# A change to a kernel

A Trainium2 kernel in raw Bass. Each change is traced through the code before it is run; then its result is given, and at the end why.

## The inputs

From the reference program:

~~~python
kernel_name = 'mk_vit_tower_d1_tok_img768_r4_2c705b'
~~~

The reference program's inputs, by name, type and shape:

~~~text
x: float32 [32, 3, 96, 96]
L0_tok_W1: float32 [768, 768]
L0_tok_b1: float32 [768]
L0_tok_W2: float32 [768, 192]
L0_tok_b2: float32 [192]
L0_attn_W_qkv: float32 [192, 4608]
L0_attn_b_qkv: float32 [4608]
L0_attn_W_proj: float32 [1536, 192]
L0_attn_b_proj: float32 [192]
L0_ffn_gate_weight: float32 [16, 192]
L0_ffn_Wg: float32 [16, 768, 192]
L0_ffn_Wu: float32 [16, 768, 192]
L0_ffn_Wd: float32 [16, 192, 768]
L0_ffn_Ws_g: float32 [384, 192]
L0_ffn_Ws_u: float32 [384, 192]
L0_ffn_Ws_d: float32 [192, 384]
~~~

## The kernel

This version passes the check below. Parts that the changes do not touch are left out, as marked.

~~~python
from contextlib import ExitStack
import concourse.bass as bass
import concourse.mybir as mybir
F32 = mybir.dt.float32
F32R = mybir.dt.float32r
BF16 = mybir.dt.bfloat16
U32 = mybir.dt.uint32
ACT = mybir.ActivationFunctionType
ALU = mybir.AluOpType
AX = mybir.AxisListType
IMAGES, SEQ, D = 32, 36, 192
N = IMAGES * SEQ
PATCH = 16
IN_DIM = 3 * PATCH * PATCH
HID = 768
HEADS = 8
QKV = HEADS * D
E, F_EXP, TOP_K, F_SH = 16, 768, 2, 384
CAP = N * TOP_K // E
EPS = 1e-5
G = 288
NG = N // G
T = 96
NT = G // T
KI = IN_DIM // 128
KH = HID // 128
DM, DR = 128, D - 128
PAIR = 72
BP = 4
NB = G // 9 // BP
BW = BP * PAIR
NQK = 24
HC = CAP // 2
KF = F_EXP // 128
KS = F_SH // 128
ROUNDS = CAP // 8
LN_LINKS = 13
QP = 2 * QKV + QKV
WC = 768
NQC = 2 * QKV // WC
XC = KI // 2
NA = N // 2
ds = bass.ds
def wait(eng, sem, value):
    if not isinstance(value, int) or value > 0:
        eng.wait_ge(sem, value)
class Chain:
    def __init__(self, eng, sem, start=0):
        self.eng, self.sem, self.n, self.off = eng, sem, start, 0
    def __call__(self, ins):
        self.n += 1
        ins.then_inc(self.sem, 1)
        self.eng.wait_ge(self.sem, self.off + self.n)
    def loop(self, turn, per):
        self.n, self.per, self.off = 0, per, turn * per
    def end(self):
        assert self.n == self.per, (self.n, self.per)
def in_parts(pe, out, x, w, start, stop, w_stationary=False):
    (xh, xl, xs), (wh, wl, whh, wrl) = x, w
    passes = [(xh, wh), (xl, wh), (xh, wl), (xs, whh), (xs[0:DR], wrl)]
    for n, (a, b) in enumerate(passes):
        a, b = (b, a) if w_stationary else (a, b)
        ins = pe.matmul(out, a, b, start=(start and n == 0), stop=(stop and n == len(passes) - 1))
    return ins
class Pick:
    def __init__(self, dve, scores, tops, topi, s_top):
        self.dve, self.scores, self.tops, self.topi, self.s_top, self.n = dve, scores, tops, topi, s_top, 0
    def steps(self, count):
        dve = self.dve
        for n in range(self.n, self.n + count):
            rs8 = slice(8 * (n // 3), 8 * (n // 3) + 8)
            if n % 3 == 0:
                ins = dve.max(self.tops[:, rs8], self.scores)
            elif n % 3 == 1:
                ins = dve.max_index(self.topi[:, rs8], self.tops[:, rs8], self.scores)
            else:
                ins = dve.match_replace(self.scores, self.tops[:, rs8], self.scores, -1.0)
            ins.then_inc(self.s_top, 1)
            dve.wait_ge(self.s_top, n + 1)
        self.n += count
# ... lines 81 to 101 left out
LN_LINKS = 6
OWNER = "AAAAAAAADADADADADADADADA" + "AD"
RING = len(OWNER)
RING_BANKS = [2, 3, 4, 5]
SCORE_BANKS = [2, 3, 0]
NSB = len(SCORE_BANKS)
PICKS_2 = [0, 0, 3, 3, 3, 3, 3, 6]
PICKS_3 = [3, 3, 3, 3, 3, 3, 3, 0]
AHEAD = 2
def owned(who, i):
    return OWNER[:i].count(who)
def vit_moe_kernel(nc, xT, W1, b1, W2, b2, Wqp, bqk, Wv, bv, bp, blocks, gateT, Wgu, Wd, Wsgu, Wsd, out):
    with ExitStack() as ctx:
        def sb(name, shape, dt=F32):
            return ctx.enter_context(nc.sbuf_tensor(name, shape, dt))
        def sem(name):
            return ctx.enter_context(nc.semaphore(name))
        out_rows = out.rearrange("a b c -> (a b) c")
        v_dram = nc.dram_tensor("v_scratch", [N, QKV], F32, kind="Internal").ap()
        x3_dram = nc.dram_tensor("x3_scratch", [N, D], F32, kind="Internal").ap()
# ... lines 122 to 134 left out
        B = [ctx.enter_context(nc.psum_tensor(f"bank{i}", [128, 512], F32)) for i in range(6)]
        ps67 = ctx.enter_context(nc.psum_tensor("bank67", [128, 1024], F32))
# ... lines 137 to 148 left out
        s_rexp = sem("s_rexp")
        s_sc = sem("s_sc")
        s_rone = sem("s_rone")
        s_topA = sem("s_topA")
# ... lines 153 to 159 left out
        def sb(name, shape, dt=F32):
            return attn.enter_context(nc.sbuf_tensor(name, shape, dt))
# ... lines 162 to 171 left out
        def logits(pe, out, ts):
            pe.matmul(out, gm[:, :], x3Tm[:, ts], start=True, stop=False)
            return pe.matmul(out, gr[:, :], x3Tr[:, ts], start=False, stop=True)
        def load_raw(sp, c):
            cs = ds(c * WC, WC)
            wait(sp, s_spm, c)
            sp.dma_start(raw[0][:, 0:WC], Wqp[0:DM, cs]).then_inc(s_rawm, 16)
            wait(sp, s_spr, c)
            sp.dma_start(raw[1][0:DR, 0:WC], Wqp[DM:D, cs]).then_inc(s_rawr, 16)
            sp.dma_start(raw[1][DR:128, 0:WC], Wqp[DM:D, cs]).then_inc(s_rawr, 16)
        def high_parts(act, c, parts, at):
            cs = ds(at * WC, WC)
            act.wait_ge(s_rawm, 16 * c + 16)
            act.activation(parts[0][:, cs], raw[0][:, 0:WC], ACT.Copy).then_inc(s_him, 1)
            act.wait_ge(s_rawr, 32 * c + 32)
            act.activation(parts[2][:, cs], raw[1][:, 0:WC], ACT.Copy).then_inc(s_hir, 1)
        def low_main(pool, c, parts, at):
            cs = ds(at * WC, WC)
            pool.wait_ge(s_him, c + 1)
            pool.tensor_tensor(parts[1][:, cs], raw[0][:, 0:WC], parts[0][:, cs].bitcast(F32),
                               ALU.subtract).then_inc(s_spm, 1)
        def low_rest(pool, c, parts, at):
            cs = ds(at * WC, WC)
            pool.wait_ge(s_hir, c + 1)
            pool.tensor_tensor(parts[3][:, cs], raw[1][0:DR, 0:WC], parts[2][0:DR, cs].bitcast(F32),
                               ALU.subtract).then_inc(s_spr, 1)
        with ExitStack() as st:
            def sb(name, shape, dt=F32):
                return st.enter_context(nc.sbuf_tensor(name, shape, dt))
            def sem(name):
                return st.enter_context(nc.semaphore(name))
# ... lines 203 to 253 left out
                def load_x(g):
                    sp.dma_start(xraw[:, :, :], xT[g]).then_inc(s_x, 16)
# ... lines 256 to 279 left out
                def stores(g):
                    for t in range(NT):
                        sp.wait_ge(s_vsb, g * 9 + 3 * t + 3)
                        sp.dma_start(v_dram[ds(g * G + t * T, T), :], vtok[0:T, t, :]).then_inc(s_vout[t], 16)
# ... lines 284 to 303 left out
                def copies(g):
                    pool.wait_ge(s_x2d, g * 2 + 2)
                    for o, i in ((x2h, x2gh), (x2l, x2gl), (x2s, x2gs)):
                        pool.tensor_copy(o[:, ds(g * G, G)], i[:, :]).then_inc(s_x2T, 1)
                def x_low(g):
                    for c in range(2):
                        ks = slice(c * XC, (c + 1) * XC)
                        pool.wait_ge(s_xh, 2 * g + c + 1)
                        pool.tensor_tensor(xl[:, ks, :], xraw[:, ks, :], xh[:, ks, :].bitcast(F32),
                                           ALU.subtract).then_inc(s_xl, 1)
# ... lines 314 to 324 left out
            def _(pe):
                def tok1(g):
                    for m in range(KH):
                        if isinstance(g, int) and g == 0:
                            pe.wait_ge(s_w1l, m + 1)
                        elif m == 0:
# ... lines 331 to 333 left out
                        for n, (w, x, k) in enumerate(parts):
                            if isinstance(g, int) and g == 0 and m == 0 and n % (3 * XC) == 0:
                                pe.wait_ge(s_xl0, k // XC + 1)
                            ins = pe.matmul(B[m % 2][:, 0:G], w[:, m, k, :], x[:, k, :],
                                            start=(n == 0), stop=(n == len(parts) - 1))
                        ins.then_inc(s_tok1, 1)
                def tok2(g):
                    pe.wait_ge(s_hT, g * KH + KH)
                    wait(pe, s_hsum, g)
                    for t in range(NT):
                        for k in range(KH):
                            ins = pe.matmul(tok_ps[:, t, :], hT[:, k, t * T:(t + 1) * T], w2[:, k, :],
                                            start=(k == 0), stop=(k == KH - 1))
                    ins.then_inc(s_tok2, 1)
# ... lines 348 to 382 left out
                def hidden(g, m):
                    act.wait_ge(s_tok1, g * KH + m + 1)
                    act.activation(hT[:, m, :], B[m % 2][:, 0:G], ACT.Relu, bias=b1s[:, m:m + 1]).then_inc(s_hT, 1)
                def root(g):
                    act.wait_ge(s_var, g + 1)
                    act.activation(std[:, :], ve[:, :], ACT.Sqrt).then_inc(s_std, 1)
                def turned(g):
                    act.wait_ge(s_x2ps, g + 1)
                    wait(act, s_x2T, g * 3)
                    act.activation(x2gh[:, :], B[2][:, 0:G], ACT.Copy).then_inc(s_x2a, 1)
                    act.activation(x2gs[0:DR, :], B[3][0:DR, 0:G], ACT.Copy).then_inc(s_x2a, 1)
                def x_high(g):
                    act.wait_ge(s_x, 16 * g + 16)
                    for c in range(2):
                        ks = slice(c * XC, (c + 1) * XC)
                        act.activation(xh[:, ks, :], xraw[:, ks, :], ACT.Copy).then_inc(s_xh, 1)
                def w1_high(m):
                    act.wait_ge(s_w1[m], 16)
                    act.activation(w1h[:, m, :, :], w1[:, m, :, :], ACT.Copy).then_inc(s_w1h, 1)
                def turn(g):
                    hidden(g + 1, 0)
                    root(g)
                    for m in range(1, KH):
                        hidden(g + 1, m)
                        if m == 3:
                            high_parts(act, g, qk_parts, g)
                    turned(g)
# ... lines 410 to 484 left out
        def items(g):
            return g * RING - 2 if not isinstance(g, int) or g > 0 else 0
        def sigmoid(dve, g, e):
            dve.wait_ge(s_rexp, g + 1)
            dve.tensor_scalar(e, e, 1.0, None, ALU.add).then_inc(s_rone, 1)
            dve.wait_ge(s_rone, g + 1)
            dve.reciprocal(e, e).then_inc(s_sc, 1)
        def close(dve, link, g):
            link.loop(g, LN_LINKS + 1)
            dve.wait_ge(s_proj, g + 1)
            if not isinstance(g, int) or g > 0:
                dve.wait_ge(s_qk, items(g) + RING)
                dve.wait_ge(s_x3out, g * NT * 16)
            dve.tensor_tensor(hsum[:, 0:2, :], B[1][0:T, 0:512].rearrange("p (t c) -> p t c", t=2)[:, :, 0:D],
                              bps[:, None, :].broadcast_to([T, 2, D]), ALU.add)
            dve.tensor_tensor(hsum[:, 2, :], proj_ps[2], bps[:, :], ALU.add).then_inc(s_hsum, 1)
            dve.wait_ge(s_hsum, g + 1)
            hg = h_all[:, ds(g * NT, NT), :]
            link(dve.tensor_tensor(hg, hg, hsum[:, :, :], ALU.add))
            layer_norm(dve, link, lambda t: h_all[:, ds(g * NT + t, 1), :].rearrange("p a d -> p (a d)"),
                       ln, g, s_var, s_std, s_xtok, spare)
            link.end()
        with ExitStack() as st:
            def sb(name, shape, dt=F32):
                return st.enter_context(nc.sbuf_tensor(name, shape, dt))
            def sem(name):
                return st.enter_context(nc.semaphore(name))
# ... lines 512 to 547 left out
            def evacuated(who, g, i):
                before = g * owned(who, RING) - 1 if not isinstance(g, int) or g > 0 else 0
                return before + owned(who, i)
            def bank(i):
                return B[RING_BANKS[i % 4]]
            @block.sync
            def _(sp):
                def load_v(g):
                    wait(sp, s_o, g * NB)
                    sp.dma_start(vp[:, :, :], v_dram[ds(g * G, G), :].rearrange(
                        "(n t) (j d) -> (t j) n d", t=9, j=HEADS)).then_inc(s_vin, 16)
                def store_x3(g):
                    sp.wait_ge(s_xtok, g * NT + NT)
                    for t in range(NT):
                        sp.dma_start(x3_dram[ds(g * G + t * T, T), :], xtok[:, t, :]).then_inc(s_x3out, 16)
# ... lines 563 to 569 left out
            def _(pe):
                def ring_free(g, i):
                    if i >= 4:
                        who = OWNER[i - 4]
                        pe.wait_ge(s_qka if who == "A" else s_qkd, evacuated(who, g, i - 3))
                def x3_turn(g, at):
                    pe.wait_ge(s_xtok, g * NT + NT)
                    ring_free(g + 1, at)
                    ring_free(g + 1, at + 1)
                    for t in range(NT):
                        ins = pe.transpose(bank(at)[:, t * T:(t + 1) * T], xtok[:, t, 0:DM], ident[0:T, 0:T])
                    ins.then_inc(s_qk, 1)
                    for t in range(NT):
                        ins = pe.transpose(bank(at + 1)[0:DR, t * T:(t + 1) * T], xtok[:, t, DM:D], ident[0:T, 0:T])
                    ins.then_inc(s_qk, 1)
                def scores(g, b):
                    if b >= NSB:
                        pe.wait_ge(s_sub, g * NB + b - NSB + 1)
                    for p in range(BP):
                        o = B[SCORE_BANKS[b % NSB]][0:PAIR, p * PAIR:(p + 1) * PAIR]
                        ts = slice((b * BP + p) * 9, (b * BP + p + 1) * 9)
                        pe.matmul(o, blkb[:, 0:PAIR], blkb[:, PAIR:2 * PAIR], start=True, stop=False)
                        pe.matmul(o, qm[:, ts, :].rearrange("p t j -> p (t j)"),
                                  km[:, ts, :].rearrange("p t j -> p (t j)"), start=False, stop=False)
                        ins = pe.matmul(o, qr[:, ts, :].rearrange("p t j -> p (t j)"),
                                        kr[:, ts, :].rearrange("p t j -> p (t j)"), start=False, stop=True)
                    ins.then_inc(s_e, 1)
                def turn_probs(g, b):
                    pe.wait_ge(s_prob, g * NB + b + 1)
                    if not isinstance(g, int) or g or b >= 2:
                        pe.wait_ge(s_atsb, g * NB + b - 1)
                    for p in range(BP):
                        ins = pe.transpose(B[4 + b % 2][0:PAIR, p * PAIR:(p + 1) * PAIR], pr[:, b % 4, p, :],
                                           ident[0:PAIR, 0:PAIR])
                    ins.then_inc(s_at, 1)
                def weigh(g, b):
                    pe.wait_ge(s_atsb, g * NB + b + 1)
                    if not isinstance(g, int) or g or b:
                        pe.wait_ge(s_ol, 2 * (g * NB + b))
                    for p in range(BP):
                        cs = slice(p * PAIR, (p + 1) * PAIR)
                        pe.matmul(B[6][:, cs], vp[:, b * BP + p, 0:DM], pt[:, b % 2, cs], start=True, stop=True)
                        ins = pe.matmul(B[7][0:DR, cs], vp[:, b * BP + p, DM:D], pt[:, b % 2, cs],
                                        start=True, stop=True)
                    ins.then_inc(s_o, 1)
                def project(g, t, batches, j0, j1):
                    pe.wait_ge(s_ol, 2 * (g * NB + batches))
                    ts = slice(t * T, (t + 1) * T)
                    for j in range(j0, j1):
                        cs = slice(j * D, (j + 1) * D)
                        ins = in_parts(pe, proj_ps[t], (oh[:, ts, j], ol[:, ts, j], os_[:, ts, j]),
                                       (ph[:, cs], pl[:, cs], phh[:, cs], prl[:, cs]), j == 0, j == HEADS - 1)
                    return ins
                def group(g):
                    first = isinstance(g, int)
                    for i in range(NQK):
                        ring_free(g, i)
                        cs, ts = slice(i * 128, (i + 1) * 128), ds(g * G, G)
                        in_parts(pe, bank(i)[:, 0:G], (x2h[:, ts], x2l[:, ts], x2s[:, ts]),
                                 (wh[:, cs], wl[:, cs], whh[:, cs], wrl[:, cs]), True, True, w_stationary=True).then_inc(s_qk, 1)
                    if not first:
                        x3_turn(g - 1, NQK)
                    last = NQK if first else RING
                    pe.wait_ge(s_qka, evacuated("A", g, last))
                    pe.wait_ge(s_qkd, evacuated("D", g, last))
                    pe.wait_ge(s_vin, g * 16 + 16)
                    for b in range(AHEAD):
                        scores(g, b)
                    for b in range(NB):
                        if b == 1 and not first:
                            pe.wait_ge(s_hsum, g)
                        if b + AHEAD < NB:
                            scores(g, b + AHEAD)
                        if b == 1 and not first:
                            logits(pe, B[1][:, 0:G], ds((g - 1) * G, G)).then_inc(s_rps, 1)
                        if b == NB - 2:
                            if first:
                                pe.wait_ge(s_spm, NQC + 2)
                                pe.wait_ge(s_spr, NQC + 2)
                            else:
                                pe.wait_ge(s_rexp, g)
                            project(g, 0, 3, 0, HEADS // 2)
                        if b == NB - 1:
                            project(g, 0, 3, HEADS // 2, HEADS)
                        turn_probs(g, b)
                        if b >= 1:
                            weigh(g, b - 1)
                    project(g, 1, 6, 0, HEADS // 2)
                    weigh(g, NB - 1)
                    project(g, 1, 6, HEADS // 2, HEADS)
                    project(g, 2, NB, 0, HEADS).then_inc(s_proj, 1)
                pe.wait_ge(s_watt, 5 * 16)
                pe.wait_ge(s_blk, 1)
                group(0)
                with pe.Fori(1, NG) as g:
                    group(g)
            def part(o, b):
                return o[:, b * 36:(b + 1) * 36, :].rearrange("p t j -> p (t j)")
            def ring_item(eng, g, i, evac):
                eng.wait_ge(s_qk, items(g) + i + 1)
                m, r = (qm, qr) if i < NQK // 2 else (km, kr)
                p, w = (i % 12) // 3, i % 3
                wait(eng, s_e, g * NB)
                if w < 2:
                    return evac(m[:, :, 2 * p + w], bank(i)[:, 0:G], bqks[:, i:i + 1])
                evac(r[:, :, 2 * p], bank(i)[0:DR, 0:G], bqks[0:DR, i:i + 1])
                return evac(r[:, :, 2 * p + 1], bank(i)[DR:128, 0:G], bqks[DR:128, i:i + 1])
            @block.scalar
            def _(act):
                def evac(o, i, bias):
                    return act.activation(o, i, ACT.Identity, bias=bias)
                def root(g):
                    act.wait_ge(s_var, g + 1)
                    act.activation(std[:, :], ve[:, :], ACT.Sqrt).then_inc(s_std, 1)
                def x3_main(g, at):
                    act.wait_ge(s_qk, items(g + 1) + at + 1)
                    act.activation(x3Tm[:, ds(g * G, G)], bank(at)[:, 0:G], ACT.Copy).then_inc(s_qka, 1)
                def exps(g, b):
                    act.wait_ge(s_sub, g * NB + b + 1)
                    act.activation(pr[:, b % 4, :, :], pr[:, b % 4, :, :], ACT.Exp).then_inc(s_exp, 1)
                def output(g, b):
                    act.wait_ge(s_o, g * NB + b + 1)
                    if not isinstance(g, int):
                        act.wait_ge(s_proj, g)
                    act.activation(part(oh, b), B[6][:, 0:BW], ACT.Copy).then_inc(s_oh, 1)
                    act.activation(part(os_, b)[0:DR], B[7][0:DR, 0:BW], ACT.Copy).then_inc(s_oh, 1)
                def group(g):
                    for i in range(NQK):
                        if OWNER[i] == "A":
                            ring_item(act, g, i, evac).then_inc(s_qka, 1)
                        if i == 3 and not isinstance(g, int):
                            root(g - 1)
                    if not isinstance(g, int):
                        x3_main(g - 1, NQK)
                    for b in range(AHEAD):
                        exps(g, b)
                    if isinstance(g, int):
                        high_parts(act, NQC, proj_parts, 0)
                    for b in range(NB):
                        act.wait_ge(s_at, g * NB + b + 1)
                        if not isinstance(g, int) or b >= 2:
                            act.wait_ge(s_o, g * NB + b - 1)
                        act.activation(pt[:, b % 2, :], B[4 + b % 2][0:PAIR, 0:BW], ACT.Copy,
                                       scale=float(D) ** -0.5).then_inc(s_atsb, 1)
                        if b + AHEAD < NB:
                            exps(g, b + AHEAD)
                        if b >= 1:
                            output(g, b - 1)
                        if b == 2 and isinstance(g, int):
                            high_parts(act, NQC + 1, proj_parts, 1)
                        if b == 1 and not isinstance(g, int):
                            act.wait_ge(s_rps, g)
                            act.activation(sel[:, ds((g - 1) * G, G)], B[1][0:E, 0:G], ACT.Exp,
                                           scale=-1.0).then_inc(s_rexp, 1)
                    output(g, NB - 1)
                group(0)
                with act.Fori(1, NG) as g:
                    group(g)
            @block.gpsimd
            def _(pool):
                def normalise(g, b):
                    pool.wait_ge(s_rec, g * NB + b + 1)
                    pool.tensor_tensor(pr[:, b % 4, :, :], pr[:, b % 4, :, :],
                                       ri[:, b % 4, :].unsqueeze(2).broadcast_to([PAIR, BP, PAIR]),
                                       ALU.mult).then_inc(s_prob, 1)
                lows = {1: (low_main, 0), 2: (low_rest, 0), 3: (low_main, 1), 4: (low_rest, 1)}
                for b in range(NB):
                    normalise(0, b)
                    if b in lows:
                        low, c = lows[b]
                        low(pool, NQC + c, proj_parts, c)
                with pool.Fori(1, NG) as g:
                    for b in range(NB):
                        normalise(g, b)
            @block.vector
            def _(dve):
                link = Chain(dve, s_dve)
                def evac(o, i, bias):
                    return dve.tensor_scalar(o, i, bias, None, ALU.add)
                def x3_rest(g, at):
                    dve.wait_ge(s_qk, items(g + 1) + at + 2)
                    dve.tensor_copy(x3Tr[:, ds(g * G, G)], bank(at + 1)[0:DR, 0:G]).then_inc(s_qkd, 1)
                def centre(g, b):
                    sc = B[SCORE_BANKS[b % NSB]][0:PAIR, 0:BW].rearrange("p (n k) -> p n k", n=BP)
                    dve.wait_ge(s_e, g * NB + b + 1)
                    dve.tensor_reduce(mx[:, b % 4, :], sc, AX.X, ALU.max).then_inc(s_max, 1)
                    dve.wait_ge(s_max, g * NB + b + 1)
                    if not isinstance(g, int) or g > 0 or b >= 4:
                        dve.wait_ge(s_at, g * NB + b - 3)
                    dve.tensor_tensor(pr[:, b % 4, :, :], sc,
                                      mx[:, b % 4, :].unsqueeze(2).broadcast_to([PAIR, BP, PAIR]),
                                      ALU.subtract).then_inc(s_sub, 1)
                def sums(g, b):
                    dve.wait_ge(s_exp, g * NB + b + 1)
                    dve.tensor_reduce(sm[:, b % 4, :], pr[:, b % 4, :, :], AX.X, ALU.add).then_inc(s_sum, 1)
                    dve.wait_ge(s_sum, g * NB + b + 1)
                    if not isinstance(g, int) or g > 0 or b >= 4:
                        dve.wait_ge(s_prob, g * NB + b - 3)
                    dve.reciprocal(ri[:, b % 4, :], sm[:, b % 4, :]).then_inc(s_rec, 1)
                def output_low(g, b):
                    dve.wait_ge(s_oh, 2 * (g * NB + b) + 1)
                    dve.tensor_tensor(part(ol, b), B[6][:, 0:BW], part(oh, b).bitcast(F32),
                                      ALU.subtract).then_inc(s_ol, 1)
                    dve.wait_ge(s_oh, 2 * (g * NB + b) + 2)
                    dve.tensor_tensor(part(os_, b)[DR:128], B[7][0:DR, 0:BW],
                                      part(os_, b)[0:DR].bitcast(F32), ALU.subtract).then_inc(s_ol, 1)
                def group(g, picks):
                    for i in range(NQK):
                        if OWNER[i] == "D":
                            ring_item(dve, g, i, evac).then_inc(s_qkd, 1)
                    if not isinstance(g, int) or g > 0:
                        x3_rest(g - 1, NQK)
                    for b in range(AHEAD):
                        centre(g, b)
                        sums(g, b)
                    for b in range(NB):
                        if b + AHEAD < NB:
                            centre(g, b + AHEAD)
                            sums(g, b + AHEAD)
                        if b >= 1:
                            output_low(g, b - 1)
                        if g and b == 1:
                            sigmoid(dve, g - 1, sel[:, (g - 1) * G:g * G])
                        if picks[b]:
                            dve.wait_ge(s_sc, 2)
                            first_picks.steps(picks[b])
                    output_low(g, NB - 1)
                dve.tensor_copy(blkb[:, :], blk[:, :]).then_inc(s_blk, 1)
                first_picks = Pick(dve, scA, topsA, topiA, s_topA)
                rounds = [[0] * NB, [0] * NB, PICKS_2, PICKS_3]
                for g in range(NG):
                    if g:
                        close(dve, link, g - 1)
                    group(g, rounds[g])
        attn.close()
        with ExitStack() as st:
            def sb(name, shape, dt=F32):
                return st.enter_context(nc.sbuf_tensor(name, shape, dt))
            def sem(name):
                return st.enter_context(nc.semaphore(name))
            wsm = sb("wsm", [DM, 2 * F_SH])
            wsr = sb("wsr", [DR, 2 * F_SH])
            wsd = sb("wsd", [128, KS, D])
            sgate = sb("sgate", [128, KS, G])
            sup = sb("sup", [128, KS, G])
            sa = sb("sa", [128, KS, G])
            ysh = sb("ysh", [T, NT, D])
            second = sb("second", [DR + E, NA + 2 * CAP])[DR:]
            scB, topsB, topiB = second[:, 0:NA], second[:, NA:NA + CAP], second[:, NA + CAP:].bitcast(U32)
            idA = sb("idA", [DR + E, CAP])[DR:]
            idB = sb("idB", [DR + E, CAP])[DR:]
            isB = sb("isB", [DR + E, CAP])[DR:]
            diff = sb("diff", [DR + E, CAP])[DR:]
            tops = sb("tops", [E, CAP])
            topf = sb("topf", [E, CAP])
            idx = sb("idx", [HC, 2, E], U32)
            scr = sb("scr", [HC, 2, E])
            idg = sb("idg", [HC, 2, 2], U32)
            ids = sb("ids", [HC, 2, 2], U32)
            wgm = [sb(f"wgm{u}", [DM, 2 * F_EXP]) for u in range(2)]
            wgr = [sb(f"wgr{u}", [DR, 2 * F_EXP]) for u in range(2)]
            wd = [sb(f"wd{u}", [128, KF, D]) for u in range(2)]
            xg = [sb(f"xg{u}", [HC, 2, D]) for u in range(2)]
            xgm = [sb(f"xgm{u}", [DM, CAP]) for u in range(2)]
            xgr = [sb(f"xgr{u}", [DR, CAP]) for u in range(2)]
            sl = sb("sl", [128, 2, 2, CAP])
            act32 = sb("act32", [128, 2, 2, CAP])
            ah = [sb(f"ah{u}", [128, KF, CAP], F32R) for u in range(2)]
            al = [sb(f"al{u}", [128, KF, CAP], F32R) for u in range(2)]
            wdh = [sb(f"wdh{u}", [128, KF, D], F32R) for u in range(2)]
            wdl = [sb(f"wdl{u}", [128, KF, D], F32R) for u in range(2)]
            ys = [sb(f"ys{u}", [HC, 2, D]) for u in range(2)]
            s_ws = sem("s_ws")
            s_x3ps = sem("s_x3ps")
            s_x3a = sem("s_x3a")
            s_x3d = sem("s_x3d")
            s_top = sem("s_top")
            s_topT = sem("s_topT")
            s_scB = sem("s_scB")
            s_pick = sem("s_pick")
            s_idx = sem("s_idx")
            s_sg = sem("s_sg")
            s_sga = sem("s_sga")
            s_sa = sem("s_sa")
            s_sd = sem("s_sd")
            s_sda = sem("s_sda")
            s_ysh = sem("s_ysh")
            s_init = sem("s_init")
            s_wgu = [sem(f"s_wgu{u}") for u in range(2)]
            s_wd = [sem(f"s_wd{u}") for u in range(2)]
            s_idg = sem("s_idg")
            s_ids = sem("s_ids")
            s_gath = [sem(f"s_gath{u}") for u in range(2)]
            s_xgt = sem("s_xgt")
            s_xga = sem("s_xga")
            s_xgd = sem("s_xgd")
            s_gu = sem("s_gu")
            s_silu = sem("s_silu")
            s_prod = sem("s_prod")
            s_ah = sem("s_ah")
            s_act = sem("s_act")
            s_wdh = sem("s_wdh")
            s_wdl = sem("s_wdl")
            s_y = sem("s_y")
            s_ys = sem("s_ys")
            s_scat = sem("s_scat")
            s_carry = sem("s_carry")
            block = st.enter_context(nc.Block())
            gu_banks = [(2, 3), (4, 5), (0, 1)]
            ysh_ps = [B[6][0:T, 0:D], B[6][0:T, 256:256 + D], B[7][0:T, 0:D]]
            ITEMS = KF // 2
            @block.sync
            def _(sp):
                sp.dma_start(wsm[:, :], Wsgu[0:DM, :]).then_inc(s_ws, 16)
                sp.dma_start(wsr[:, :], Wsgu[DM:D, :]).then_inc(s_ws, 16)
                sp.dma_start(wsd[:, :, :], Wsd).then_inc(s_ws, 16)
                def load_gu(e, u):
                    sp.dma_start(wgm[u][:, :], Wgu[ds(e, 1), 0:DM, :].rearrange("a p f -> (a p) f")).then_inc(s_wgu[u], 16)
                    sp.dma_start(wgr[u][:, :], Wgu[ds(e, 1), DM:D, :].rearrange("a p f -> (a p) f")).then_inc(s_wgu[u], 16)
                def load_d(e, u):
                    sp.dma_start(wd[u][:, :, :], Wd[ds(e, 1)].rearrange("a p k d -> (a p) k d")).then_inc(s_wd[u], 16)
                for e in range(2):
                    load_gu(e, e)
                    load_d(e, e)
                sp.wait_ge(s_xtok, NG * NT)
                for t in range(NT):
                    sp.dma_start(x3_dram[N - G + t * T:N - G + (t + 1) * T, :], xtok[:, t, :]).then_inc(s_x3out, 16)
                with sp.Fori(0, NG) as g:
                    sp.wait_ge(s_ysh, g + 1)
                    for t in range(NT):
                        sp.dma_start(out_rows[ds(g * G + t * T, T), :], ysh[:, t, :]).then_inc(s_init, 16)
                with sp.Fori(1, E // 2) as i:
                    for u in range(2):
                        e = 2 * i + u
                        sp.wait_ge(s_gu, (e - 2) * ITEMS + ITEMS)
                        load_gu(e, u)
                        sp.wait_ge(s_wdl, e - 1)
                        load_d(e, u)
            @block.tensor
            def _(pe):
                def gate_up_sh(g, m):
                    xm, xr = x3Tm[:, ds(g * G, G)], x3Tr[:, ds(g * G, G)]
                    if not isinstance(g, int) or g > 0:
                        pe.wait_ge(s_sga, (g - 1) * KS + m + 1)
                    for w in range(2):
                        o = B[gu_banks[m][w]][:, 0:G]
                        fs = slice(w * F_SH + m * 128, w * F_SH + (m + 1) * 128)
                        pe.matmul(o, wsm[:, fs], xm, start=True, stop=False)
                        ins = pe.matmul(o, wsr[:, fs], xr, start=False, stop=True)
                    ins.then_inc(s_sg, 1)
                def down_sh(g):
                    pe.wait_ge(s_sa, g * KS + KS)
                    wait(pe, s_sda, g * NT)
                    for t in range(NT):
                        for k in range(KS):
                            ins = pe.matmul(ysh_ps[t], sa[:, k, t * T:(t + 1) * T], wsd[:, k, :],
                                            start=(k == 0), stop=(k == KS - 1))
                    ins.then_inc(s_sd, 1)
                pe.wait_ge(s_ws, 3 * 16)
                gate_up_sh(0, 0)
                pe.wait_ge(s_xtok, NG * NT)
                for t in range(NT):
                    pe.transpose(B[6][:, t * T:(t + 1) * T], xtok[:, t, 0:DM], ident[0:T, 0:T])
                for t in range(NT):
                    ins = pe.transpose(B[7][0:DR, t * T:(t + 1) * T], xtok[:, t, DM:D], ident[0:T, 0:T])
                ins.then_inc(s_x3ps, 1)
                gate_up_sh(0, 1)
                pe.wait_ge(s_x3a, 1)
                pe.wait_ge(s_x3d, 1)
                logits(pe, B[6][:, 0:G], slice(N - G, N)).then_inc(s_rps, 1)
                pe.wait_ge(s_hsum, NG)
                gate_up_sh(0, 2)
                gate_up_sh(1, 0)
                pe.wait_ge(s_rexp, NG)
                down_sh(0)
                gate_up_sh(1, 1)
                gate_up_sh(1, 2)
                with pe.Fori(1, NG - 1) as g:
                    gate_up_sh(g + 1, 0)
                    down_sh(g)
                    gate_up_sh(g + 1, 1)
                    gate_up_sh(g + 1, 2)
                down_sh(NG - 1)
                pe.wait_ge(s_sda, NG * NT)
                pe.wait_ge(s_pick, 6)
                for n in range(2):
                    for h in range(2):
                        src = (topf, tops)[n]
                        ins = pe.transpose(B[5][0:HC, (2 * n + h) * E:(2 * n + h + 1) * E],
                                           src[:, h * HC:(h + 1) * HC], ident[0:E, 0:E])
                ins.then_inc(s_topT, 1)
                pe.wait_ge(s_idx, 2)
                def turn_tokens(i, u):
                    e = 2 * i + u
                    pe.wait_ge(s_gath[u], 32 * i + 32)
                    wait(pe, s_xga, e)
                    wait(pe, s_xgd, e)
                    for h in range(2):
                        pe.transpose(B[5][:, h * HC:(h + 1) * HC], xg[u][:, h, 0:DM], ident[0:HC, 0:HC])
                        ins = pe.transpose(B[4][0:DR, h * HC:(h + 1) * HC], xg[u][:, h, DM:D],
                                           ident[0:HC, 0:HC])
                    ins.then_inc(s_xgt, 1)
                def gate_up(e, u, n):
                    r = (ITEMS * u + n) % 2
                    if not isinstance(e, int) or e * ITEMS + n >= 2:
                        pe.wait_ge(s_prod, e * ITEMS + n - 1)
                    for w in range(2):
                        for m in range(2):
                            o = B[2 * w + r][:, m * CAP:(m + 1) * CAP]
                            f = w * F_EXP + (2 * n + m) * 128
                            pe.matmul(o, wgm[u][:, f:f + 128], xgm[u][:, :], start=True, stop=False)
                            ins = pe.matmul(o, wgr[u][:, f:f + 128], xgr[u][:, :], start=False, stop=True)
                    ins.then_inc(s_gu, 1)
                def down(i, u):
                    e = 2 * i + u
                    pe.wait_ge(s_wdl, e + 1)
                    pe.wait_ge(s_act, e * ITEMS + ITEMS - 1)
                    if not isinstance(e, int) or e >= 2:
                        pe.wait_ge(s_ys, 2 * e - 2)
                    for h in range(2):
                        parts = [(a, w, k) for k in range(KF) for a, w in
                                 ((ah[u], wdh[u]), (ah[u], wdl[u]), (al[u], wdh[u]))]
                        for n, (a, w, k) in enumerate(parts):
                            if h == 0 and n == len(parts) * (ITEMS - 1) // ITEMS:
                                pe.wait_ge(s_act, e * ITEMS + ITEMS)
                            ins = pe.matmul(B[6 + u][0:HC, h * 256:h * 256 + D], a[:, k, h * HC:(h + 1) * HC],
                                            w[:, k, :], start=(n == 0), stop=(n == len(parts) - 1))
                    ins.then_inc(s_y, 1)
                def turn(i, u):
                    e = 2 * i + u
                    pe.wait_ge(s_xga, e + 1)
                    pe.wait_ge(s_xgd, e + 1)
                    pe.wait_ge(s_wgu[u], 32 * i + 32)
                    gate_up(e, u, 0)
                    if not isinstance(e, int) or e > 0:
                        down(*((i, 0) if u else (i - 1, 1)))
                    gate_up(e, u, 1)
                    if not isinstance(e, int) or e < E - 1:
                        turn_tokens(*((i + 1, 0) if u else (i, 1)))
                    gate_up(e, u, 2)
                turn_tokens(0, 0)
                turn(0, 0)
                turn(0, 1)
                with pe.Fori(1, E // 2 - 1) as i:
                    turn(i, 0)
                    turn(i, 1)
                turn(E // 2 - 1, 0)
                turn(E // 2 - 1, 1)
                down(E // 2 - 1, 1)
            @block.scalar
            def _(act):
                act.activation(scB[:, 0:G], sel[:, N // 2:N // 2 + G], ACT.Copy).then_inc(s_scB, 1)
                def item(g, m):
                    act.wait_ge(s_sg, g * KS + m + 1)
                    if not isinstance(g, int) or g > 0:
                        act.wait_ge(s_sa, (g - 1) * KS + m + 1)
                    act.activation(sgate[:, m, :], B[gu_banks[m][0]][:, 0:G], ACT.Silu)
                    act.activation(sup[:, m, :], B[gu_banks[m][1]][:, 0:G], ACT.Copy).then_inc(s_sga, 1)
                def output_sh(g):
                    act.wait_ge(s_sd, g + 1)
                    wait(act, s_init, g * NT * 16)
                    for t in range(NT):
                        act.activation(ysh[:, t, :], ysh_ps[t], ACT.Copy).then_inc(s_sda, 1)
                act.wait_ge(s_var, NG)
                act.activation(std[:, :], ve[:, :], ACT.Sqrt).then_inc(s_std, 1)
                item(0, 0)
                act.wait_ge(s_x3ps, 1)
                act.activation(x3Tm[:, N - G:N], B[6][:, 0:G], ACT.Copy).then_inc(s_x3a, 1)
                item(0, 1)
                act.wait_ge(s_rps, NG)
                act.activation(scB[:, G:2 * G], B[6][0:E, 0:G], ACT.Exp, scale=-1.0).then_inc(s_rexp, 1)
                item(0, 2)
                item(1, 0)
                output_sh(0)
                item(1, 1)
                item(1, 2)
                with act.Fori(1, NG - 1) as g:
                    item(g + 1, 0)
                    output_sh(g)
                    item(g + 1, 1)
                    item(g + 1, 2)
                output_sh(NG - 1)
                def tokens_main(e, u):
                    act.wait_ge(s_xgt, e + 1)
                    act.activation(xgm[u][:, :], B[5][:, 0:CAP], ACT.Copy).then_inc(s_xga, 1)
                def silu(e, u, n):
                    r = (ITEMS * u + n) % 2
                    act.wait_ge(s_gu, e * ITEMS + n + 1)
                    act.activation(sl[:, r, :, :], B[r][:, 0:2 * CAP].rearrange("p (m c) -> p m c", m=2),
                                   ACT.Silu).then_inc(s_silu, 1)
                def turn(i, u):
                    e = 2 * i + u
                    act.wait_ge(s_wd[u], 16 * i + 16)
                    if not isinstance(e, int) or e >= 2:
                        act.wait_ge(s_y, e - 1)
                    act.activation(wdh[u][:, :, :], wd[u][:, :, :], ACT.Copy).then_inc(s_wdh, 1)
                    silu(e, u, 0)
                    silu(e, u, 1)
                    if not isinstance(e, int) or e < E - 1:
                        tokens_main(e + 1, 1 - u)
                    silu(e, u, 2)
                tokens_main(0, 0)
                turn(0, 0)
                turn(0, 1)
                with act.Fori(1, E // 2 - 1) as i:
                    turn(i, 0)
                    turn(i, 1)
                turn(E // 2 - 1, 0)
                turn(E // 2 - 1, 1)
            @block.gpsimd
            def _(pool):
                def product(g, m):
                    pool.wait_ge(s_sga, g * KS + m + 1)
                    wait(pool, s_sd, g)
                    pool.tensor_tensor(sa[:, m, :], sgate[:, m, :], sup[:, m, :], ALU.mult).then_inc(s_sa, 1)
                def residual(g):
                    pool.wait_ge(s_sda, g * NT + NT)
                    pool.tensor_tensor(ysh[:, :, :], ysh[:, :, :], h_all[:, ds(g * NT, NT), :],
                                       ALU.add).then_inc(s_ysh, 1)
                for m in range(KS):
                    product(0, m)
                with pool.Fori(0, NG - 1) as g:
                    product(g + 1, 0)
                    residual(g)
                    product(g + 1, 1)
                    product(g + 1, 2)
                residual(NG - 1)
                pool.wait_ge(s_idx, 2)
                def carry_wait(n):
                    wait(pool, s_carry, n)
                    pool.tensor_tensor(pspare[:, 0:1], pspare[:, 1:2], pspare[:, 1:2], ALU.mult).then_inc(s_carry, 1)
                def gather(e, u, n):
                    if not isinstance(e, int) or e >= 2:
                        pool.wait_ge(s_xgt, e - 1)
                    pool.tensor_copy(idg[:, u, :], idx[:, :, ds(e, 1)].rearrange("p h a -> p (h a)")).then_inc(s_idg, 1)
                    pool.wait_ge(s_idg, e + 1)
                    carry_wait(n)
                    for h in range(2):
                        pool.indirect_dma_start(xg[u][:, h, :], None, x3_dram,
                                                bass.IndirectOffsetOnAxis(ap=idg[:, u, h:h + 1], axis=0)
                                                ).then_inc(s_gath[u], 16)
                def scatter(e, u, n):
                    pool.wait_ge(s_ys, 2 * e + 2)
                    wait(pool, s_scat, e * 32)
                    pool.tensor_copy(ids[:, u, :], idx[:, :, ds(e, 1)].rearrange("p h a -> p (h a)")).then_inc(s_ids, 1)
                    pool.wait_ge(s_ids, e + 1)
                    carry_wait(n)
                    for h in range(2):
                        pool.indirect_dma_start(out_rows, bass.IndirectOffsetOnAxis(ap=ids[:, u, h:h + 1], axis=0),
                                                ys[u][:, h, :], None, compute_op=ALU.add).then_inc(s_scat, 16)
                pool.wait_ge(s_x3out, 16 * NT * NG)
                gather(0, 0, 0)
                gather(1, 1, 1)
                gather(2, 0, 2)
                pool.wait_ge(s_init, NG * NT * 16)
                scatter(0, 0, 3)
                gather(3, 1, 4)
                with pool.Fori(1, E // 2 - 1) as i:
                    scatter(2 * i - 1, 1, 4 * i + 1)
                    gather(2 * i + 2, 0, 4 * i + 2)
                    scatter(2 * i, 0, 4 * i + 3)
                    gather(2 * i + 3, 1, 4 * i + 4)
                for e in range(E - 3, E):
                    scatter(e, e % 2, E + e)
                pool.wait_ge(s_scat, E * 32)
            @block.vector
            def _(dve):
                close(dve, Chain(dve, s_dve), NG - 1)
                dve.wait_ge(s_x3ps, 1)
                dve.tensor_copy(x3Tr[:, N - G:N], B[7][0:DR, 0:G]).then_inc(s_x3d, 1)
                sigmoid(dve, NG - 1, scB[:, G:2 * G])
                first_picks = Pick(dve, scA, topsA, topiA, s_topA)
                first_picks.n = sum(PICKS_2 + PICKS_3)
                first_picks.steps(3 * ROUNDS - first_picks.n)
                dve.wait_ge(s_scB, 1)
                Pick(dve, scB, topsB, topiB, s_top).steps(3 * ROUNDS)
                rev = slice(None, None, -1)
                dve.tensor_copy(idA, topiA)
                dve.tensor_copy(idB, topiB).then_inc(s_pick, 1)
                dve.tensor_tensor(isB, topsB[:, rev], topsA, ALU.is_gt).then_inc(s_pick, 1)
                dve.tensor_tensor(tops[:, :], topsA, topsB[:, rev], ALU.max).then_inc(s_pick, 1)
                dve.wait_ge(s_pick, 3)
                dve.scalar_tensor_tensor(diff, idB[:, rev], float(NA), idA, ALU.add, ALU.subtract).then_inc(s_pick, 1)
                dve.wait_ge(s_pick, 4)
                dve.tensor_tensor(diff, diff, isB, ALU.mult).then_inc(s_pick, 1)
                dve.wait_ge(s_pick, 5)
                dve.tensor_tensor(topf[:, :], diff, idA, ALU.add).then_inc(s_pick, 1)
                dve.wait_ge(s_topT, 1)
                dve.tensor_copy(idx[:, :, :], B[5][0:HC, 0:2 * E].rearrange("p (h e) -> p h e", h=2)).then_inc(s_idx, 1)
                dve.tensor_copy(scr[:, :, :], B[5][0:HC, 2 * E:4 * E].rearrange("p (h e) -> p h e", h=2)).then_inc(s_idx, 1)
                dve.wait_ge(s_idx, 2)
                def tokens_rest(e, u):
                    dve.wait_ge(s_xgt, e + 1)
                    dve.tensor_copy(xgr[u][:, :], B[4][0:DR, 0:CAP]).then_inc(s_xgd, 1)
                def product(e, u, n):
                    r = (ITEMS * u + n) % 2
                    dve.wait_ge(s_silu, e * ITEMS + n + 1)
                    dve.tensor_tensor(act32[:, r, :, :], B[2 + r][:, 0:2 * CAP].rearrange("p (m c) -> p m c", m=2),
                                      sl[:, r, :, :], ALU.mult).then_inc(s_prod, 1)
                    dve.wait_ge(s_prod, e * ITEMS + n + 1)
                    if n == 0 and (not isinstance(e, int) or e >= 2):
                        dve.wait_ge(s_y, e - 1)
                    high = ah[u][:, 2 * n:2 * n + 2, :]
                    dve.tensor_copy(high, act32[:, r, :, :]).then_inc(s_ah, 1)
                    dve.wait_ge(s_ah, e * ITEMS + n + 1)
                    dve.tensor_tensor(al[u][:, 2 * n:2 * n + 2, :], act32[:, r, :, :], high.bitcast(F32),
                                      ALU.subtract).then_inc(s_act, 1)
                def weighted(e, u):
                    dve.wait_ge(s_y, e + 1)
                    if not isinstance(e, int) or e >= 2:
                        dve.wait_ge(s_scat, 32 * (e - 1))
                    for h in range(2):
                        dve.tensor_scalar(ys[u][:, h, :], B[6 + u][0:HC, h * 256:h * 256 + D],
                                          scr[:, h, ds(e, 1)], None, ALU.mult).then_inc(s_ys, 1)
                def turn(i, u):
                    e = 2 * i + u
                    product(e, u, 0)
                    dve.wait_ge(s_wdh, e + 1)
                    dve.tensor_tensor(wdl[u][:, :, :], wd[u][:, :, :], wdh[u][:, :, :].bitcast(F32),
                                      ALU.subtract).then_inc(s_wdl, 1)
                    if not isinstance(e, int) or e > 0:
                        weighted(e - 1, 1 - u)
                    product(e, u, 1)
                    if not isinstance(e, int) or e < E - 1:
                        tokens_rest(e + 1, 1 - u)
                    product(e, u, 2)
                tokens_rest(0, 0)
                turn(0, 0)
                turn(0, 1)
                with dve.Fori(1, E // 2 - 1) as i:
                    turn(i, 0)
                    turn(i, 1)
                turn(E // 2 - 1, 0)
                turn(E // 2 - 1, 1)
                weighted(E - 1, 1)
def kernel(**inputs):
    import numpy as _np
    import concourse.bacc as _bacc
    from concourse import mybir as _mybir
    from concourse.bass_utils import run_bass_kernel_spmd as _run
    a = {k: _np.asarray(v) for k, v in inputs.items()}
    x = a["x"].reshape(IMAGES, 3, 6, PATCH, 6, PATCH).transpose(0, 2, 4, 1, 3, 5).reshape(NG, G, KI, 128)
    Wq, Wk, Wv = _np.split(a["L0_attn_W_qkv"], 3, axis=1)
    bq, bk, bv = _np.split(a["L0_attn_b_qkv"], 3)
    def tiles(w):
        w = w.reshape(-1, 4, 2, D)
        rest = w[:, :, :, DM:].reshape(-1, 4, 1, 128)
        return _np.concatenate([w[:, :, :, :DM], rest], axis=2).reshape(-1, 12, 128)
    rows = _np.arange(PAIR) < PAIR // 2
    blocks = _np.zeros((2, 2 * PAIR), _np.float32)
    blocks[0, :PAIR], blocks[1, :PAIR] = rows, ~rows
    blocks[0, PAIR:], blocks[1, PAIR:] = _np.where(~rows, -1e30, 0), _np.where(rows, -1e30, 0)
    arrays = {
        "xT": x.transpose(0, 3, 2, 1),
        "W1": a["L0_tok_W1"].reshape(KI, 128, KH, 128).transpose(2, 1, 0, 3),
        "b1": a["L0_tok_b1"].reshape(KH, 128).T,
        "W2": a["L0_tok_W2"].reshape(KH, 128, D).transpose(1, 0, 2),
        "b2": a["L0_tok_b2"],
        "Wqp": _np.concatenate([tiles(Wq).reshape(D, QKV), tiles(Wk).reshape(D, QKV),
                                a["L0_attn_W_proj"].reshape(HEADS, D, D).transpose(1, 0, 2).reshape(D, QKV)], axis=1),
        "bqk": _np.concatenate([tiles(bq), tiles(bk)], axis=1)[0].T,
        "Wv": Wv, "bv": bv,
        "bp": a["L0_attn_b_proj"],
        "blocks": blocks,
        "gateT": a["L0_ffn_gate_weight"].T,
        "Wgu": _np.concatenate([a["L0_ffn_Wg"].transpose(0, 2, 1), a["L0_ffn_Wu"].transpose(0, 2, 1)], axis=2),
        "Wd": a["L0_ffn_Wd"].transpose(0, 2, 1).reshape(E, KF, 128, D).transpose(0, 2, 1, 3),
        "Wsgu": _np.concatenate([a["L0_ffn_Ws_g"].T, a["L0_ffn_Ws_u"].T], axis=1),
        "Wsd": a["L0_ffn_Ws_d"].T.reshape(KS, 128, D).transpose(1, 0, 2),
    }
    nc = _bacc.Bacc("TRN2", target_bir_lowering=False, num_devices=1)
    feed, args = {}, []
    for name, v in arrays.items():
        v = _np.ascontiguousarray(v)
        feed[f"in_{name}"] = v
        args.append(nc.dram_tensor(f"in_{name}", v.shape, _mybir.dt.from_np(v.dtype), kind="ExternalInput").ap())
    args.append(nc.dram_tensor("out_0", (IMAGES, SEQ, D), _mybir.dt.float32, kind="ExternalOutput").ap())
    vit_moe_kernel(nc, *args)
    r = _run(nc, [feed], core_ids=[0])
    return r.results[0]["out_0"]
~~~

## The check

Each version is built for the chip and then run in the instruction-level simulator with its race detector on. The run must end, and the outputs must be finite and agree with the reference within bounds. A version can fail by a data race, a semaphore race, a deadlock, NaN or inf, wrong values, a read of memory that it has not written, or a refusal by the build. The simulator fills memory that was never written with NaN and refuses most reads of bytes that still belong to an earlier tile.

## Change 1, to the kernel above

~~~diff
--- before.py
+++ after.py
@@ -788,7 +788,7 @@
                             sums(g, b + AHEAD)
                         if b >= 1:
                             output_low(g, b - 1)
-                        if g and b == 1:
+                        if g and b == 2:
                             sigmoid(dve, g - 1, sel[:, (g - 1) * G:g * G])
                         if picks[b]:
                             dve.wait_ge(s_sc, 2)
@@ -1137,11 +1137,12 @@
                 close(dve, Chain(dve, s_dve), NG - 1)
                 dve.wait_ge(s_x3ps, 1)
                 dve.tensor_copy(x3Tr[:, N - G:N], B[7][0:DR, 0:G]).then_inc(s_x3d, 1)
-                sigmoid(dve, NG - 1, scB[:, G:2 * G])
                 first_picks = Pick(dve, scA, topsA, topiA, s_topA)
                 first_picks.n = sum(PICKS_2 + PICKS_3)
                 first_picks.steps(3 * ROUNDS - first_picks.n)
+                sigmoid(dve, NG - 1, scB[:, G:2 * G])
                 dve.wait_ge(s_scB, 1)
+                dve.wait_ge(s_sc, NG)
                 Pick(dve, scB, topsB, topiB, s_top).steps(3 * ROUNDS)
                 rev = slice(None, None, -1)
                 dve.tensor_copy(idA, topiA)
~~~

### Trace

1. Hunk by hunk.
 - `group`: the guard of `sigmoid(dve, g - 1, sel[...])` goes from `b == 1` to `b == 2`. It touches `sel`, `s_rexp`, `s_rone` and `s_sc`.
 - Tail: `sigmoid(dve, NG - 1, scB[:, G:2 * G])` moves from before `first_picks.steps` to after it. It touches `scB`, `s_rexp`, `s_rone`, `s_sc`.
 - Tail: `dve.wait_ge(s_sc, NG)` is added before the second `Pick`.

2. Constants: N=1152, G=288, NG=4, NB=8, NA=576=2G, CAP=144, ROUNDS=18. The first half of the scores, by its later use with `float(NA)`, is groups 0 and 1. The definition of `scA` is in a left-out part.

3. Does the first pick in group 2 see finished scores? `PICKS_2` is [0,0,3,...], so the first is at b=2. In that iteration the code runs `sigmoid(dve, 1, ...)` and then `dve.wait_ge(s_sc, 2)`. Group 1 raised `s_sc` to 1 and group 2 raises it to 2 at the reciprocal. The wait is met by the instruction issued just before it, and only then does `dve.max` read. Had `PICKS_2[1]` been nonzero, DVE would have stuck at 1; it is 0.

4. Group 3: `PICKS_3` starts with 3 at b=0 and b=1, when `s_sc` is already 2. The scores that the picks work on are columns 0 to 575, while sigmoid(2) at b=2 touches `sel[:, 576:864]`. These are disjoint. Afterwards `s_sc` is 3 and the waits for 2 still hold, all increments coming from DVE itself.

5. Inside sigmoid, are the counts right? For g-1 = 0, 1, 2 the waits are `s_rexp` 1, 2, 3 and `s_rone` 1, 2, 3. ACT increments `s_rexp` in group g at b=1 after `act.wait_ge(s_rps, g)`. PE's logits need `s_hsum` g, given by `close` before the group starts. None of these needs sigmoid.

6. Does the delay close a cycle? At b=2 DVE now runs centre(g,4), sums(g,4) and output_low(g,1) before waiting on `s_rexp`. Centre(g,4) waits `s_at` g*8+1, which PE gives by turn_probs(g,0). Output_low(g,1) waits `s_oh` from ACT's output(g,1), issued at ACT's b=2, later than the Exp that raises `s_rexp`. So the sigmoid wait is already met. PE's `wait_ge(s_rexp, g)` at b=6 depends on ACT only. No cycle.

7. Did the old wait on `s_rexp` at b=1 cover another access? Next on DVE, in group 3 after the three pick steps of b=1, come centre(g,4) into `pr[:, 0]`, guarded by `s_at`; the `ri[:, 0]` write, guarded by `s_prob` g*8+1; and output_low(g,1), guarded by `s_oh`. The earlier reader of `ol` and `os_` is project of the previous group, closed by `dve.wait_ge(s_proj, g + 1)` in `close`. B[1] is read by DVE only in `close`, again after `s_proj`. Nothing leaned on it.

8. ACT in the last block reads `sel[:, N // 2:N // 2 + G]` with no wait. Is the group-2 reciprocal still ordered before it, one iteration later? DVE is strict FIFO by the Trainium skill's PSUM page. Centre(3,5) is issued at b=3 with its `s_sub` increment after that reciprocal, and ACT's exps(3,5) waits `s_sub` 30. That engine-attached increment puts the reciprocal before ACT's later copy.

9. Tail, first picks: `n` starts at 21+21=42, leaving 54-42=12 steps. They read scores finished in group 2, each followed by its own `s_topA` wait; the removed `s_rexp` 4 wait concerned `scB[:, G:2 * G]` only. No other engine waits directly for sigmoid(3): `down_sh(0)` waits on ACT's `s_rexp`, and PE's later wait is on `s_pick` 6.

10. Tail, second picks. ACT writes `scB[:, G:2 * G]` and increments `s_rexp` to 4; sigmoid waits for 4, adds 1, waits `s_rone` 4, and takes the reciprocal. Previously the twelve picks stood between that write and the `scB` reads. The gap is gone, and the Trainium skill's VectorE page says same-engine read-after-write is unsafe without a semaphore. The new `dve.wait_ge(s_sc, NG)` asks for 4; increments are 3 in the groups plus 1 here, so exactly 4. The first half is covered by `s_scB` 1. Thus it neither races nor hangs.

11. Operands are unchanged in engine, memory and dtype; no space grows. The body of `layer_norm` and the allocation lines are left out, but the moved lines touch none of its listed operands.

12. Weighing: no fault found. The riskiest access is `dve.max` on `scB` right after the reciprocal, closed by `dve.wait_ge(s_sc, NG)`; the next is the group-2 pick, closed by `wait_ge(s_sc, 2)` after the sigmoid of the same iteration. The version is forecast to pass.

Verdict before the run: it passes the check (chance of passing: 95 in 100).

### Result

The version passed the check.

## Why change 1 passed

A near version failed with a data race:

~~~text
RaceCondition: Single-core race (core 0)
READ(second) without proper synchronization with prior op WRITE(second) which is DVE instruction #513, but this READ is only synchronized with DVE instructions through #512.
Prior Instruction I-4812 : DVE Reciprocal wait:S[s_rone]>=4 out=[dt.float32@second_set+55584:[[864, 16], [1, 288]]] in=[dt.float32@second_set+55584:[[864, 16], [1, 288]]]  update:S[s_sc]++1
Current Instruction I-4814 : DVE Max wait:S[s_scB]>=1 out=[dt.float32@second_set+55872:[[864, 16], [1, 8]]] in=[dt.float32@second_set+55296:[[864, 16], [1, 576]]]  update:S[s_top]++1
~~~

From that version to this one:

~~~diff
--- before.py
+++ after.py
@@ -1143,4 +1143,5 @@
                 sigmoid(dve, NG - 1, scB[:, G:2 * G])
                 dve.wait_ge(s_scB, 1)
+                dve.wait_ge(s_sc, NG)
                 Pick(dve, scB, topsB, topiB, s_top).steps(3 * ROUNDS)
                 rev = slice(None, None, -1)
~~~

The easiest place to break is the tail. Moving `sigmoid(dve, NG - 1, scB[:, G:2 * G])` after the first picks puts its in-place reciprocal directly before the second `Pick`, whose `dve.max` reads all 576 columns of `scB`. Program order on the Vector engine is not enough: the Trainium skill's VectorE page says a same-engine read-after-write is unsafe without a semaphore.

The near version has only `dve.wait_ge(s_scB, 1)`, and that semaphore is raised by ACT's copy into the first half. Its message names Reciprocal I-4812, updating `s_sc`, and Max I-4814, waiting on `s_scB`. The read was synchronized through DVE #512, while the write is #513. The added `dve.wait_ge(s_sc, NG)` asks for 4: three reciprocals in groups 1 to 3 and one in the tail, so it requires the last one and can be met.

In the kernel before the change, the twelve remaining first-pick steps, each with an `s_topA` increment and wait, stood between the reciprocal and the `scB` read.

The move from `b == 1` to `b == 2` holds because `PICKS_2` has zeros at 0 and 1. Group 2's first pick follows `sigmoid` in the same iteration, and `dve.wait_ge(s_sc, 2)` requires that second reciprocal.

The trace in hindsight. The forecast was right. Step 10 decided it: it named the lost gap of twelve picks, the same-engine hazard, and the new wait with its exact count of 4. The near version's message confirms the hazard, and the pass confirms that the wait closes it and can be met. The recounts hold: 21 + 21 = 42 of 54 steps, `s_sub` 30 for centre(3,5), `s_at` g*8+1 for centre(g,4). Steps 2 to 4 place `scA` on columns 0 to 575 by inference, since its definition is left out; step 11 rests partly on the unseen `layer_norm`. The pass settles for the simulator the doubts of steps 6 and 8, the possible cycle and ACT's copy of `sel`. The chip was not run.

To carry over. When a producer is moved next to a reader on the Vector engine, check which semaphore waits of the displaced instructions had separated them, and that a wait on the increment of the producer or of a later Vector compute instruction, directly or through another engine's wait and increment, with an exactly reachable count, or an explicit drain, now stands between.
